# A change to a kernel

A Trainium2 kernel in raw Bass. Each change is traced through the code before it is run; then its result is given, and at the end why.

## The inputs

The reference program's inputs, by name, type and shape:

~~~text
x: float32 [8, 512, 256]
ctx_1024: float32 [8, 64, 256]
mask_BxS2_bf1: bool [8, 64]
mask_Bx1x1xS2_ff1: float32 [8, 1, 1, 64]
mask_SxS2_ik1: int32 [512, 64]
g_xattn: float32 [4]
g_ffn: float32 [4]
L0_xattn_Wq: float32 [256, 256]
L0_xattn_bq: float32 [256]
L0_xattn_Wkv: float32 [256, 512]
L0_xattn_bkv: float32 [512]
L0_xattn_Wo: float32 [256, 256]
L0_xattn_bo: float32 [256]
L0_ffn_gamma_light: float32 [256]
L0_ffn_wq_light: float32 [256, 512]
L0_ffn_wkv_light: float32 [256, 1024]
L0_ffn_wo_light: float32 [512, 256]
L0_ffn_q_routing_token: float32 [256]
L0_ffn_kv_routing_token: float32 [256]
L0_ffn_gamma_heavy: float32 [256]
L0_ffn_wq_heavy: float32 [256, 512]
L0_ffn_wkv_heavy: float32 [1024, 256]
L0_ffn_wo_heavy: float32 [512, 256]
L1_xattn_Wq: float32 [256, 256]
L1_xattn_bq: float32 [256]
L1_xattn_Wk: float32 [256, 256]
L1_xattn_bk: float32 [256]
L1_xattn_Wv: float32 [256, 256]
L1_xattn_bv: float32 [256]
L1_xattn_Wo: float32 [256, 256]
L1_xattn_bo: float32 [256]
L1_ffn_ln_gamma: float32 [256]
L1_ffn_ln_beta: float32 [256]
L1_ffn_fc1_q: int32 [256, 1024]
L1_ffn_fc1_scales: float32 [2, 1024]
L1_ffn_fc1_bias: float32 [1024]
L1_ffn_fc2_q: int32 [1024, 256]
L1_ffn_fc2_scales: float32 [8, 256]
L1_ffn_fc2_bias: float32 [256]
L2_xattn_Wq: float32 [256, 256]
L2_xattn_bq: float32 [256]
L2_xattn_Wk: float32 [256, 256]
L2_xattn_bk: float32 [256]
L2_xattn_Wv: float32 [256, 256]
L2_xattn_bv: float32 [256]
L2_ffn_wf: float32 [256, 256]
L2_ffn_uf: float32 [256, 256]
L2_ffn_bf: float32 [256]
L2_ffn_wi: float32 [256, 256]
L2_ffn_ui: float32 [256, 256]
L2_ffn_bi: float32 [256]
L2_ffn_wc: float32 [256, 256]
L2_ffn_uc: float32 [256, 256]
L2_ffn_bc: float32 [256]
L2_ffn_wo: float32 [256, 256]
L2_ffn_uo: float32 [256, 256]
L2_ffn_bo: float32 [256]
L2_ffn_in_c: float32 [256]
L3_xattn_w_q: float32 [256, 256]
L3_xattn_b_q: float32 [256]
L3_xattn_w_k: float32 [256, 256]
L3_xattn_b_k: float32 [256]
L3_xattn_w_v: float32 [256, 256]
L3_xattn_b_v: float32 [256]
L3_xattn_w_o: float32 [256, 256]
L3_xattn_b_o: float32 [256]
L3_ffn_gate_w: float32 [8, 256]
L3_ffn_rms_w: float32 [256]
L3_ffn_W1: float32 [8, 704, 256]
L3_ffn_W2: float32 [8, 704, 256]
L3_ffn_W3: float32 [8, 256, 704]
~~~

## The kernel

This version passes the check below. Parts that the changes do not touch are left out, as marked.

~~~python
from contextlib import ExitStack
from math import exp
import concourse.bass as bass
from concourse import mybir
import numpy as np
F32 = mybir.dt.float32
BF16 = mybir.dt.bfloat16
I32 = mybir.dt.int32
U8 = mybir.dt.uint8
ALU = mybir.AluOpType
ACT = mybir.ActivationFunctionType
AX_X = mybir.AxisListType.X
P = 128
B, S, D = 8, 512, 256
TB = S // P
NT = B * TB
KD = D // P
# ... lines 18 to 116 left out
def flamingo_kernel(nc, T, out, stages):
    ctx = ExitStack()
    with ctx:
# ... lines 120 to 149 left out
        xnT = sb("xnT", [P, KD, S])
# ... lines 151 to 155 left out
        PS = ctx.enter_context(nc.psum_tensor("PS", [P, 8, 512], F32))
# ... lines 157 to 259 left out
        def act_copy_xnT(act, s, i, banks=(0, 1), dst=xnT):
# ... lines 261 to 264 left out
        env.LN_MARKS, env.PS, env.act_copy_xnT, env.const = LN_MARKS, PS, act_copy_xnT, const
# ... lines 266 to 269 left out
        env.x_updated, env.xn, env.xnT, env.zeros_ready = x_updated, xn, xnT, zeros_ready
# ... lines 271 to 418 left out
    s.sems = {n: sem(f"{s.name}_{n}") for n in (
        "k_psum", "k_ready", "v_psum", "v_ready", "keys", "zeroed", "setup", "q_psum", "q_ready", "swap_psum", "swap_read", "q_roped",
        "scores", "max_ready", "maxT_psum", "maxT_ready", "shifted_psum", "exp_ready", "pv_psum",
        "den_psum", "recip_ready", "o_ready", "y_psum", "biased")}
# ... lines 423 to 449 left out
def xattn_pe(pe, e, s):
    PS, nc = e.PS, e.nc
# ... lines 452 to 478 left out
    def query(b, f):
        pe.wait_ge(s.xnT_ready, KD * (b + 1))
        for k in range(KD):
            last = nc.tensor.matmul(PS[:, BANK_M + f, :], s.wq[:, k, f * P:(f + 1) * P], e.xnT[:, k, :],
# ... lines 483 to 579 left out
        nc.tensor.matmul(out, e.const("before"), m.picked[:, TB * NE:(2 * TB + 1) * NE], start=True, stop=False)
# ... lines 581 to 591 left out
        now, before, old, route, place = turn_of(s, n)
# ... lines 593 to 692 left out
    u.sems = {n: sem(f"{s.name}_unit_{n}") for n in ("summed", "mean", "squared", "scaled", "ready", "product", "dot", "dots")}
# ... lines 694 to 724 left out
def xattn_act(act, order, e, s):
    PS, nc = e.PS, e.nc
# ... lines 727 to 733 left out
    def copy_xnT(b, k):
        act.wait_ge(s.xnT_psum, KD * b + k + 1)
        wait_for(act, s.sems["q_psum"], KD * b)
        nc.scalar.activation(e.xnT[:, k, :], PS[:, BANK_M + k, :], ACT.Copy).then_inc(s.xnT_ready, 1)
# ... lines 738 to 828 left out
        now, before, old, route, place = turn_of(s, n)
# ... lines 830 to 878 left out
    PS = e.PS
# ... lines 880 to 1075 left out
        now, before, old, route, place = turn_of(s, n)
# ... lines 1077 to 1261 left out
        now, before, old, route, place = turn_of(s, n)
# ... lines 1263 to 1305 left out
    s.sems = {n: sem(f"{s.name}_{n}") for n in (
        "setup", "var2_ready", "rstd2_ready", "hn_ready", "up_psum", "y_ready", "down_psum", "residual", "added")}
# ... lines 1308 to 1312 left out
    PS, nc = e.PS, e.nc
# ... lines 1314 to 1367 left out
    PS, nc = e.PS, e.nc
# ... lines 1369 to 1436 left out
    PS = e.PS
# ... lines 1438 to 1524 left out
    s.sems = {n: sem(f"{s.name}_{n}") for n in (
        "k_psum", "k_ready", "qk_psum", "qk_ready", "v_psum", "v_ready", "scores", "shifted_ready",
        "exp_ready", "pT_psum", "pT_ready", "out_psum")}
# ... lines 1528 to 1578 left out
def xattn2_out(pe, e, s, j, bank=0):
# ... lines 1580 to 1663 left out
def xattn2_add(dve, e, s, j, bank=0):
# ... lines 1665 to 1669 left out
def xattn2_last_pe(pe, e, s):
    f, j = s.next, B - 1
    pe.wait_ge(f.weights_loaded, 16 * len(f.loads))
    pe.wait_ge(f.xnT_ready, KD)
    ffn2_gate_of_rows(pe, e, f, 0)
    pe.wait_ge(s.previous.sems["added"], NT)
    ffn2_gate_of_rows(pe, e, f, 2)
    xattn2_turn_rows(pe, e, s, j)
    pe.wait_ge(f.sems["c_ready"], 1)
    ffn2_gate_of_state(pe, e, f, 0)
    xattn2_scores(pe, e, s, j)
    ffn2_gate_of_state(pe, e, f, 2)
    ffn2_own(pe, e, f, 0)
    ffn2_own(pe, e, f, 1)
    xattn2_turn_probs(pe, e, s, j)
    ffn2_own(pe, e, f, 2)
    xattn2_out(pe, e, s, j, bank=4)
    ffn2_own(pe, e, f, 3)
    pe.wait_ge(e.x_updated, f.x_before)
    ffn2_gate_of_rows(pe, e, f, 1)
    pe.wait_ge(f.sems["own_ready"], TB)
    e.pe_transpose_xn(pe, f, 1)
    ffn2_gate_of_state(pe, e, f, 1)
def xattn2_last_act(act, order, e, s):
    f, j = s.next, B - 1
    xattn2_copy_rows(act, e, s, j)
    act.wait_ge(f.weights_loaded, 16 * len(f.loads))
    xattn2_exponentials(act, e, s, j)
    xattn2_copy_probs(act, e, s, j)
    for n, g in enumerate((0, 2, 1)):
        if g == 1:
            e.act_copy_xnT(act, f, 1)
        for m in range(KD):
            act.wait_ge(f.sems["gate_psum"], KD * n + m + 1)
            ffn2_gate(e, f, g, m)
def xattn2_last_dve(dve, order, e, s):
    f, j = s.next, B - 1
    dve.wait_ge(f.weights_loaded, 16 * len(f.loads))
    xattn2_norm(dve, order, e, s, j)
    dve.tensor_copy(f.cT, f.c0.rearrange("p (k o) -> p k o", o=1).broadcast_to([P, KD, S])).then_inc(f.sems["c_ready"], 1)
    xattn2_rows(dve, e, s, j)
    ffn2_variance(dve, order, e, f, 1)
    xattn2_shift(dve, order, e, s, j)
    e.ln_apply(dve, f, 1)
    xattn2_sums(dve, order, e, s, j)
    ffn2_own_rows(dve, e, f, 0, 0)
    ffn2_own_rows(dve, e, f, 0, 1)
    xattn2_add(dve, e, s, j, bank=4)
    ffn2_own_rows(dve, e, f, 0, 2)
    ffn2_own_rows(dve, e, f, 0, 3)
    ffn2_state(dve, order, e, f, 0)
def xattn2_last_pool(pool, order, e, s):
    xattn2_power(pool, e, s, B - 1)
    e.pool_rstd(pool, s.next, 1)
GATES = ("f", "i", "c")
def plan_ffn2(s, T, sem, small):
    s.w.at = s.w.at + 2 * KD * FF
    take = s.w.take
    s.wx = [take(KD, D) for _ in GATES]
    s.wc = [take(KD, D) for _ in GATES]
    s.wo, s.uo = take(KD, D), take(KD, D)
    s.w.at = s.previous.previous.w.at
    s.bg = take(3, KD)
    s.bo, s.c0 = take(D), take(KD)
    for g, n in enumerate(GATES):
        s.loads.append((s.wx[g], T[f"L2_ffn_w{n}"].rearrange("p (k n) -> p k n", k=KD)))
        s.loads.append((s.wc[g], T[f"L2_ffn_u{n}"].rearrange("p (k n) -> p k n", k=KD)))
        s.loads.append((s.bg[:, g, :], T[f"L2_ffn_b{n}"]))
    s.loads += [(s.wo, T["L2_ffn_wo"].rearrange("p (k n) -> p k n", k=KD)),
                (s.uo, T["L2_ffn_uo"].rearrange("p (k n) -> p k n", k=KD)),
                (s.bo, T["L2_ffn_bo"].broadcast_to([P, D])), (s.c0, T["L2_ffn_in_c"])]
    take = s.a.take
    s.cT = take(KD, S)
    s.gates = take(3, KD, S)
    s.a.at = s.a.end - (NT + TB) * D
    s.own = take(NT, D)
    s.last = take(TB, D)
    s.var_ready, s.rstd_ready, s.ln_ready, s.xnT_psum, s.xnT_ready = (
        s.own_sem(f"{s.name}_own_{n}") for n in ("var_ready", "rstd_ready", "ln_ready", "xnT_psum", "xnT_ready"))
    s.sems = {n: s.own_sem(f"{s.name}_{n}") for n in (
        "gate_psum", "gate_ready", "c_ready", "own_psum", "own_ready", "last_psum", "last_ready", "sum_ready", "pool_sum", "tanh_ready")}
# ... lines 1751 to 1761 stand in the diff
            last = e.nc.tensor.matmul(e.PS[:, 2 + KD * g + m, :], s.wc[g][:, k, m * P:(m + 1) * P], s.cT[:, k, :],
                                      start=False, stop=k == KD - 1)
        last.then_inc(s.sems["gate_psum"], 1)
def ffn2_own(pe, e, s, t):
    for k in range(KD):
        last = e.nc.tensor.matmul(e.PS[:, t // 2, (t % 2) * D:(t % 2 + 1) * D], e.xnT[:, k, t * P:(t + 1) * P],
                                  s.wo[:, k, :], start=k == 0, stop=k == KD - 1)
    last.then_inc(s.sems["own_psum"], 1)
def ffn2_pe(pe, e, s):
    PS, nc = e.PS, e.nc
# ... lines 1772 to 1780 stand in the diff
        for g in range(3):
            ffn2_gate_of_state(pe, e, s, g)
            if g == 1:
                pe.wait_ge(s.sems["own_ready"], TB * (i + 1))
                e.pe_transpose_xn(pe, s, i + 1)
    pe.wait_ge(s.sems["c_ready"], B + 1)
    for t in range(TB):
        for k in range(KD):
            last = nc.tensor.matmul(PS[:, 2 + t // 2, (t % 2) * D:(t % 2 + 1) * D], s.cT[:, k, t * P:(t + 1) * P],
                                    s.uo[:, k, :], start=k == 0, stop=k == KD - 1)
    last.then_inc(s.sems["last_psum"], 1)
def ffn2_gate(e, s, g, m):
    e.nc.scalar.activation(s.gates[:, g, m, :], e.PS[:, 2 + KD * g + m, :], ACT.Tanh if g == 2 else ACT.Sigmoid,
                           bias=s.bg[:, g, m:m + 1]).then_inc(s.sems["gate_ready"], 1)
def ffn2_act(act, order, e, s):
    NG = 3 * KD
    with act.Fori(1, B) as i:
        act.wait_ge(s.sems["c_ready"], i + 1)
        for g in range(3):
            for m in range(KD):
                act.wait_ge(s.sems["gate_psum"], NG * i + KD * g + m + 1)
                ffn2_gate(e, s, g, m)
            if g == 1:
                e.act_copy_xnT(act, s, i + 1)
SUMS_ON_DVE = 2
def tail_tanh(act, e, f, b):
    if b < SUMS_ON_DVE:
        act.wait_ge(f.sems["sum_ready"], b + 1)
    else:
        act.wait_ge(f.sems["pool_sum"], b - SUMS_ON_DVE + 1)
    own = f.own[:, b * TB:(b + 1) * TB, :]
    e.nc.scalar.activation(own, own, ACT.Tanh).then_inc(f.sems["tanh_ready"], 1)
def tail_sum(dve, e, f, b):
    own = f.own[:, b * TB:(b + 1) * TB, :]
    if b == 0:
        last = e.PS[:, 2:4, :].rearrange("p b (t d) -> p (b t) d", d=D)
        dve.wait_ge(f.sems["own_ready"], NT)
        dve.wait_ge(f.sems["last_psum"], 1)
        dve.tensor_tensor(own, last, own, ALU.add).then_inc(f.sems["sum_ready"], 1)
        dve.tensor_copy(f.last, last).then_inc(f.sems["last_ready"], 1)
    else:
        dve.wait_ge(f.sems["last_ready"], 1)
        dve.tensor_tensor(own, own, f.last, ALU.add).then_inc(f.sems["sum_ready"], 1)
def tail_sum_on_pool(pool, e, f, b):
    pool.wait_ge(f.sems["own_ready"], NT)
    pool.wait_ge(f.sems["last_ready"], 1)
    own = f.own[:, b * TB:(b + 1) * TB, :]
    e.nc.gpsimd.tensor_tensor(own, own, f.last, ALU.add).then_inc(f.sems["pool_sum"], 1)
def tail_add(dve, e, f, b):
    dve.wait_ge(f.sems["tanh_ready"], b + 1)
    tiles = e.x_all[:, b * TB:(b + 1) * TB, :]
    dve.scalar_tensor_tensor(tiles, f.own[:, b * TB:(b + 1) * TB, :], f.gate, tiles, ALU.mult, ALU.add).then_inc(e.x_updated, TB)
def ffn2_variance(dve, order, e, s, i):
    for t in range(TB):
        e.ln_stats(dve, order, i, t)
    e.ln_variance(dve, order, s)
def ffn2_own_rows(dve, e, s, i, t):
    dve.wait_ge(s.sems["own_psum"], TB * i + 2 * (t // 2) + 2)
    dve.tensor_tensor(s.own[:, i * TB + t, :], e.PS[:, t // 2, (t % 2) * D:(t % 2 + 1) * D], s.bo, ALU.add)\
        .then_inc(s.sems["own_ready"], 1)
def ffn2_state(dve, order, e, s, i):
    NG = 3 * KD
    dve.wait_ge(s.sems["gate_ready"], NG * i + 2 * KD)
    dve.wait_ge(s.sems["c_ready"], i + 1)
    dve.wait_ge(s.sems["gate_psum"], NG * (i + 1))
    order.mark(dve.tensor_tensor(s.cT, s.cT, s.gates[:, 0, :, :], ALU.mult))
    dve.wait_ge(s.sems["gate_ready"], NG * (i + 1))
    order.mark(dve.tensor_tensor(s.gates[:, 1, :, :], s.gates[:, 1, :, :], s.gates[:, 2, :, :], ALU.mult))
    order.settle()
    dve.tensor_tensor(s.cT, s.cT, s.gates[:, 1, :, :], ALU.add).then_inc(s.sems["c_ready"], 1)
def ffn2_dve(dve, order, e, s):
    with dve.Fori(1, B) as i:
        order.turn(i, e.LN_MARKS + 2, first=1)
        for t in range(TB):
            ffn2_own_rows(dve, e, s, i, t)
        e.dve_layernorm(dve, order, s, i + 1)
        ffn2_state(dve, order, e, s, i)
    order.end(B)
def ffn2_pool(pool, order, e, s):
    with pool.Fori(1, B) as i:
# ... lines 1861 to 1890 left out
    m.sems = {n: sem(f"{s.name}_{n}") for n in (
        "norm_var", "norm_rstd", "norm_ready", "y_ready", "residual", "yT_psum", "yT_ready", "lr_psum", "lr_ready",
        "xn_shift", "diff_ready", "ratio_ready", "share_ready", "picked", "ranks_psum", "ranks_ready", "slots", "meta_ready")}
# ... lines 1894 to 1924 left out
    s.sems = {n: sem(f"{s.name}_{n}") for n in (
        "tiles_ready", "rowT_psum", "rowT_ready", "up_psum", "gate_psum", "silu_ready", "meta_part", "meta_ready",
        "h_ready", "hT_psum", "hT_ready", "y_psum", "y_copied")}
# ... lines 1928 to 1932 left out
def moe_buffers(e, s):
# ... lines 1934 to 1939 left out
    m.result = e.xnT[:, :, :].rearrange("p k n -> p (k n)").rearrange("p (b d) -> p b d", d=D)
# ... lines 1941 to 1968 left out
    PS, nc = e.PS, e.nc
# ... lines 1970 to 2024 left out
    PS, nc = e.PS, e.nc
# ... lines 2026 to 2072 left out
    PS = e.PS
# ... lines 2074 to 2182 left out
    s.earlier = s.a.take(TB, S)
# ... lines 2184 to 2198 left out
    s.sems = {n: sem(f"{s.name}_{n}") for n in (
        "setup", "sumsq_ready", "rnorm_ready", "unit_ready", "dots_ready", "cd_psum",
        "shifted", "cd_exp", "cd_final", "cd_log", "cd_u", "score_row", "score_psum", "score_ready", "score_stored",
        "scores_spread", "slots_ready",
        "forth_loaded0", "forth_loaded1", "zero_rows", "results_stored", "light_x", "merged")}
# ... lines 2204 to 2212 left out
        p.heavy, p.sems = heavy, {n: sem(f"{s.name}_{part}_{n}") for n in names}
# ... lines 2214 to 2310 left out
def colt_pe(pe, e, s):
    PS, nc = e.PS, e.nc
# ... lines 2313 to 2325 left out
    def keys(p, j):
# ... lines 2327 to 2336 left out
        for k in range(KD):
            last = nc.tensor.matmul(PS[:, BANK[p.heavy, "k", j], :], s.wk[p.heavy][:, k, m * P:(m + 1) * P], e.xnT[:, k, :],
                                    start=k == 0, stop=k == KD - 1)
        last.then_inc(p.sems["k_psum"], 1)
    def values_of_tokens(p, j):
# ... lines 2342 to 2346 left out
        for t in range(TB):
            for k in range(KD):
                last = nc.tensor.matmul(PS[:, BANK[p.heavy, "v", j], t * P:(t + 1) * P], e.xnT[:, k, t * P:(t + 1) * P],
# ... lines 2350 to 2359 left out
    def queries(p, j):
# ... lines 2361 to 2366 left out
        x, wide = (s.hxT, NQ) if p.heavy else (e.xnT, S)
# ... lines 2368 to 2498 left out
def colt_act(act, order, e, s):
    PS, nc = e.PS, e.nc
# ... lines 2501 to 2503 left out
    def copy_xT(p, i):
        for k in range(KD):
            act.wait_ge(p.sems["xT_psum"], KD * (i - 1 if p.heavy else i) + k + 1)
            nc.scalar.activation(e.xnT[:, k, :], PS[:, BANK[p.heavy, "x", KD * i + k], :], ACT.Copy).then_inc(p.sems["xT_ready"], 1)
# ... lines 2508 to 2609 left out
    PS = e.PS
# ... lines 2611 to 2908 left out
~~~

## The check

Each version is built for the chip and then run in the instruction-level simulator with its race detector on. The run must end, and the outputs must be finite and agree with the reference within bounds. A version can fail by a data race, a semaphore race, a deadlock, NaN or inf, wrong values, a read of memory that it has not written, or a refusal by the build. The simulator fills memory that was never written with NaN and refuses most reads of bytes that still belong to an earlier tile.

## Change 1, to the kernel above

~~~diff
--- before.py
+++ after.py
@@ -1751,11 +1751,13 @@
     s.looks_ahead = True
     s.entered = s.previous
     s.pe, s.act, s.dve, s.pool = ffn2_pe, ffn2_act, ffn2_dve, ffn2_pool
+def ffn2_part_of_rows(pe, e, s, g, m):
+    for k in range(KD):
+        e.nc.tensor.matmul(e.PS[:, 2 + KD * g + m, :], s.wx[g][:, k, m * P:(m + 1) * P], e.xnT[:, k, :],
+                           start=k == 0, stop=False)
 def ffn2_gate_of_rows(pe, e, s, g):
     for m in range(KD):
-        for k in range(KD):
-            e.nc.tensor.matmul(e.PS[:, 2 + KD * g + m, :], s.wx[g][:, k, m * P:(m + 1) * P], e.xnT[:, k, :],
-                               start=k == 0, stop=False)
+        ffn2_part_of_rows(pe, e, s, g, m)
 def ffn2_gate_of_state(pe, e, s, g):
     for m in range(KD):
         for k in range(KD):
@@ -1772,9 +1774,10 @@
     NG = 3 * KD
     with pe.Fori(1, B) as i:
         pe.wait_ge(s.xnT_ready, KD * (i + 1))
-        pe.wait_ge(s.sems["gate_ready"], NG * i)
         for g in range(3):
-            ffn2_gate_of_rows(pe, e, s, g)
+            for m in range(KD):
+                pe.wait_ge(s.sems["gate_ready"], NG * (i - 1) + (2 * KD if g else 0) + m + 1)
+                ffn2_part_of_rows(pe, e, s, g, m)
         for t in range(TB):
             ffn2_own(pe, e, s, t)
         pe.wait_ge(s.sems["c_ready"], i + 1)
~~~

### Trace

1. The diff, hunk by hunk.
   - Hunk 1 adds `ffn2_part_of_rows(pe, e, s, g, m)`. It holds the KD matmuls of one (g, m) into bank `2 + KD * g + m`, reading `s.wx[g]` and `e.xnT`. `ffn2_gate_of_rows` now calls it for each m.
   - Hunk 2, in `ffn2_pe`, removes the single wait `gate_ready >= NG * i`. It adds six waits, one before each part: `NG * (i - 1) + (2 * KD if g else 0) + m + 1`. Banks 2 to 7 and semaphore `gate_ready` are touched. No buffer or shape changes.

2. Hunk 1. Is the helper the same instruction stream? The old body was `for m: for k: matmul(..., start=k == 0, stop=False)`. The new one is `for m` around a call that runs `for k` with the same operands and flags. `xattn2_last_pe` calls `ffn2_gate_of_rows(pe, e, f, 0)`, then 2, then 1, and gets the same six pairs of matmuls. The helper is defined before its callers run. The output is 512 fp32, one bank, as before.

3. The constants of the wait. D = 256 and P = 128, so KD = 2, NG = 6, B = 8. The waits in iteration i are:
   - g=0: 6(i-1)+1 and 6(i-1)+2;
   - g=1: 6(i-1)+5 and 6(i-1)+6;
   - g=2: 6(i-1)+5 and 6(i-1)+6.

   The term for g=1 does not equal KD * g, so the increment order must be written out.

4. Increments for sequence 0, in `xattn2_last_act`: `for n, g in enumerate((0, 2, 1))`, each m calling `ffn2_gate`, which does `then_inc(gate_ready, 1)`. Count 1 is bank 2, 2 is bank 3, 3 is bank 6, 4 is bank 7, 5 is bank 4, 6 is bank 5.
   - PE at i=1 waits 1 for bank 2 and 2 for bank 3: exact.
   - It waits 5 for bank 4 and 6 for bank 5: exact, because g=1 came last.
   - It waits 5 and 6 for banks 6 and 7, whose reads were counts 3 and 4: more than needed.

5. Increments from sequence 1 on, in `ffn2_act`: g runs 0, 1, 2. For sequence j the counts are 6j+1 and 6j+2 for banks 2 and 3, 6j+3 and 6j+4 for banks 4 and 5, 6j+5 and 6j+6 for banks 6 and 7.
   - PE at i=2 (j=1) waits 7 and 8 for banks 2 and 3: exact. It waits 11 and 12 for banks 4 and 5, which were read at 9 and 10: later than needed. It waits 11 and 12 for banks 6 and 7: exact.
   - i=4: 19, 20, then 23, 24, then 23, 24; the reads ended at 19, 20, 21, 22, 23, 24.
   - i=7: 37, 38, then 41, 42, then 41, 42; the reads of sequence 6 ended at 37 to 42.

   The 2*KD offset for g=1 covers both orders. No start=True matmul can overwrite a bank that ScalarE still reads.

6. Can a `gate_ready` value be reached by a different increment? The only printed increments are in `ffn2_gate`, all on ScalarE, whose queue the Trainium skill describes as strict FIFO. The increment sits on the activation itself, so it fires on completion. Sequence i's gates cannot run ahead either: they need `gate_psum >= NG * i + ...`, which PE raises only in `ffn2_gate_of_state` after these waits. At PE's six waits the count is therefore at most 6i, and each value names one activation.

7. PSUM bank collision: PE now writes bank 2 while ScalarE may still read another bank. At i=1, PE may write 2 and 3 while ScalarE reads 4 or 5. At i=2 it may write 2 and 3 while ScalarE reads 6 or 7. With count 11 reached, PE writes bank 4 while ScalarE reads 7. With count 5 reached at i=1, PE writes 4 while ScalarE reads 5. After the m=0 part comes the wait for 6i, so banks 5, 6 and 7 are written with no gate read left. The Trainium skill's PSUM page makes the hazard one of bank and quadrant; no pair here shares a bank. Its `has_written` clearing also stops at the bank, so `start=True` in bank 2 does not disturb the others, and their groups are already complete.

8. Did the removed wait order something else? After g=2, m=1, PE has waited 6(i-1)+4+2 = 6i, the old value. `ffn2_own`, `wait_ge(c_ready, i + 1)`, the state matmuls and the transposes all follow it. Only the early parts moved ahead, and they read `e.xnT` and `s.wx` and write banks 2, 3, 4.

9. Is `e.xnT` complete for the early reads? `pe.wait_ge(s.xnT_ready, KD * (i + 1))` remains first. At i=1 it needs 4, raised by `act_copy_xnT(act, f, 1)` placed before the g=1 gates. At i=2 it needs 6, raised after g=1 and before g=2. The copy body is left out; its count use is unchanged. The next overwrite of `xnT` follows PE's `pe_transpose_xn(pe, s, i + 1)`, issued after this iteration's rows and own matmuls. TensorE matmuls complete in program order, so those reads are done.

10. Could another engine still use bank 2, 3 or 4 at i=1? `xattn2_out(..., bank=4)` and `xattn2_add(..., bank=4)` use bank 4. PE passed `pe.wait_ge(e.x_updated, f.x_before)` before its sequence-0 g=1 rows wrote banks 4 and 5. Banks 2 and 3 have held gate sums since the start of `xattn2_last_pe`, and count 1 or 2 ends their read. VectorE's own rows read banks 0 and 1 only, and `tail_sum` reads 2 and 3 only after the loop.

11. Deadlock: does a gate that PE waits for need something PE issues later? At i=1, counts 5 and 6 need `gate_psum` 5 and 6, from `ffn2_gate_of_state(pe, e, f, 1)` before the loop. At i=2, counts 11 and 12 need `gate_psum` 11 and 12 from iteration 1. ScalarE's copy before them needs the transposes issued after g=1 of iteration 1. No wait exceeds the old 6i, so no new cycle is possible.

12. Gates and state. ScalarE overwrites `s.gates` only after `c_ready >= i + 1`, unchanged. VectorE overwrites `cT` after `gate_psum >= NG * (i + 1)`, unchanged, and the new early matmuls do not read `cT`.

13. Build: the waits use a loop register in `NG * (i - 1) + constant`; at i=1 the smallest value is 1, never negative. `ffn2_act` already uses six waits of similar affine form. After the loop, PE writes banks 2 and 3 behind `c_ready >= B + 1`, which follows `gate_ready` 48.

14. Weighing. The riskiest new access is the early `start=True` write to bank 4 at i=1, where g=1 was read last. The wait `2 * KD + m + 1` = 5 closes it exactly; for later i it is conservative. Banks 2 and 3 close on counts 6(i-1)+1 and 6(i-1)+2. No fault was found; what remains is the small uncertainty of lowering the extra register waits. The forecast is a pass.

Verdict before the run: it passes the check (chance of passing: 95 in 100).

### Result

The version passed the check. It also gave the right result on a Trainium2 chip.

## Why change 1 passed

A near version failed with a data race:

~~~text
PsumBankConflict: PSUM bank conflict (core 0): Activation READ(PS) and the earlier PE WRITE(PS) both use PSUM bank 4, partitions 0-31, and nothing orders them: the earlier instruction is PE instruction #5362 and engine Activation is only synchronized with PE instructions through #5354.
Prior Instruction I-18944 :  PE Matmult out=[dt.float32@PS_set+2048:[[4096, 128], [1, 512]]] in=[dt.float32@xnT_set+512:[[1024, 128], [1, 512]], dt.float32@mem_set+14080:[[35532, 128], [1, 128]]] start_tensor_calc=False stop_tensor_calc=False tile_size=(128, 128) tile_position=(0, 0) 
[cut]
~~~

From that version to this one:

~~~diff
--- before.py
+++ after.py
@@ -1777,5 +1777,5 @@
         for g in range(3):
             for m in range(KD):
-                pe.wait_ge(s.sems["gate_ready"], NG * (i - 1) + KD * g + m + 1)
+                pe.wait_ge(s.sems["gate_ready"], NG * (i - 1) + (2 * KD if g else 0) + m + 1)
                 ffn2_part_of_rows(pe, e, s, g, m)
         for t in range(TB):
~~~

The weak place is the first trip, i = 1. There `gate_ready` counts left by `xattn2_last_act` follow `enumerate((0, 2, 1))`: counts 1 and 2 are banks 2 and 3, counts 3 and 4 are banks 6 and 7, counts 5 and 6 are banks 4 and 5. The wait `NG * (i - 1) + (2 * KD if g else 0) + m + 1` asks 5 before bank 4 and 6 before bank 5, which are exactly their reads. From i = 2 the order is 0, 1, 2, and the same wait is only later than needed for g = 1.

The near version used `KD * g`, so at i = 1 it asked 3 and 4 for banks 4 and 5, which are met by the reads of banks 6 and 7. Its message fits: a PE write at `PS_set+2048`, which is 4 × 512, bank 4, from `xnT_set+512`, the k = 1 half of a rows matmul, against an Activation read of bank 4 with nothing ordering them. The message prints no trip number; i = 1 is likely, since for later trips `KD * g` matches the order.

The deciding count comes from the code. The Trainium skill's PSUM page supplies the rule that two engines on one bank and quadrant must be ordered. The run on the chip also gave the right result.

The trace in hindsight. The forecast was right. Steps 4 and 5 decided it: writing out both orders gave 5 and 6 for banks 4 and 5 at i = 1, and 11 and 12 at i = 2 against reads at 9 and 10. Step 3 had already noticed that the g = 1 term is not `KD * g`, the very difference from the near version. Step 9 rested on the left-out body of `act_copy_xnT`, step 10 on the unseen value of `f.x_before`, and step 13 on how register waits lower. The pass shows no fault from these in the simulator, and the correct chip result agrees.

To carry over. When one semaphore wait is split into a wait per PSUM bank, list which bank each count stands for in the peeled first trip as well as in the loop, since the producer's order may differ between them.
